# A change to a kernel

A Trainium2 kernel in raw Bass. Each change is traced through the code before it is run; then its result is given, and at the end why.

## The inputs

The reference program's inputs, by name, type and shape:

~~~text
x: float32 [8, 1024, 64]
adj: float32 [1024, 1024]
L0_gnn_H: float32 [1024, 64]
L0_gnn_W: float32 [64, 64]
L0_gnn_W_ind: float32 [64, 64]
L0_gnn_a_node: float32 [64]
L0_gnn_a_gn: float32 [64]
L0_gnn_a_ge: float32 [64]
L0_gnn_fcW: float32 [64, 128]
L0_gnn_fcb: float32 [128]
L0_gnn_av: float32 [128]
L1_gnn_node_embeddings: float32 [1024, 16]
L1_gnn_Wq: float32 [64, 64]
L1_gnn_bq: float32 [64]
L1_gnn_Wk: float32 [64, 64]
L1_gnn_bk: float32 [64]
L1_gnn_Wv: float32 [64, 64]
L2_gnn_embedding: float32 [1024, 16]
L2_gnn_weight: float32 [16, 3, 64, 64]
L2_gnn_bias: float32 [16, 64]
L3_gnn_net_params: float32 [8192]
~~~

## The kernel

This version passes the check below. Parts that the changes do not touch are left out, as marked.

~~~python
from contextlib import ExitStack
import concourse.bass as bass
from concourse import mybir
F32 = mybir.dt.float32
F32R = mybir.dt.float32r
BF16 = mybir.dt.bfloat16
I32 = mybir.dt.int32
ALU = mybir.AluOpType
ACT = mybir.ActivationFunctionType
AX = mybir.AxisListType
P = 128
B = 8
N = 1024
F = 64
E = 64
NT = N // P
BP = B // 2
BF = B * F
HALF = N // 2
D = 16
# ... lines 21 to 45 left out
W_BQ = W_V + P
W_BK = W_BQ + 1
W_EMB = W_BK + 1
W_L3 = W_EMB + NT * D
WW = W_L3 + 2 * P
def program(nc, x_nat, x_tr, adj_tr, h_nat, h_tr, consts, weights, w01, w2, emb_bias, out):
    ctx = ExitStack()
    with ctx:
        def sb(name, shape, dt=F32):
            return ctx.enter_context(nc.sbuf_tensor(name, shape, dt))
        stage_sems = []
        def sem(name):
            stage_sems.append(nc.alloc_semaphore(name))
            return stage_sems[-1]
# ... lines 60 to 63 left out
        PS = ctx.enter_context(nc.psum_tensor("PS", [P, 8, 512], F32))
# ... lines 65 to 67 left out
        WT = sb("WT", [P, WW])
        SLOT = NT * BF
# ... lines 70 to 86 left out
        def wt(at, n, rows=P):
            return WT[0:rows, at:at + n]
        def tile(t):
            return slice(t * P, (t + 1) * P)
        def groups(ap):
            return ap.rearrange("p (b f) -> p b f", f=F)
# ... lines 93 to 106 left out
        def norm_stats(dve, source, groups):
            for i in groups:
                ins = dve.bn_stats(LN_ST[:, i, :], source(i))
            link(dve, ins)
        def norm_scales(dve, n, at=0):
            g = slice(at, at + n)
            even, odd = LN_ST[:, g, 1], LN_ST[:, g, 4]
            a, b, v, m, y = (t[:, g] for t in (LN_A, LN_B, LN_V, LN_M, LN_Y))
            dve.tensor_tensor(m, even, odd, ALU.add)
            dve.tensor_tensor(v, LN_ST[:, g, 2], LN_ST[:, g, 5], ALU.add)
            link(dve, dve.tensor_tensor(a, even, odd, ALU.subtract))
            link(dve, dve.scalar_tensor_tensor(b, a, 16.0, a, ALU.mult, ALU.mult))
            dve.tensor_scalar(m, m, 0.5, None, ALU.mult)
            link(dve, dve.tensor_tensor(v, v, b, ALU.add))
            link(dve, dve.tensor_scalar(v, v, 1.0 / F, EPS, ALU.mult, ALU.add))
            link(dve, dve.tensor_scalar(a.bitcast(I32), v.bitcast(I32), 1, None, ALU.logical_shift_right))
            link(dve, dve.tensor_scalar(y.bitcast(I32), a.bitcast(I32), -1.0, float(0x5F3759DF), ALU.mult, ALU.add))
            for _ in range(3):
                link(dve, dve.scalar_tensor_tensor(a, v, -0.5, y, ALU.mult, ALU.mult))
                link(dve, dve.tensor_tensor(b, a, y, ALU.mult))
                link(dve, dve.scalar_tensor_tensor(y, b, 1.5, y, ALU.add, ALU.mult))
        def spread_feature(ap):
            return ap.unsqueeze(3).broadcast_to([ap.shape[0], ap.shape[1], ap.shape[2], F])
        def norm_apply(engine, x, n_at, tiles, graphs):
            def scale(t):
                return spread_feature(t[:, n_at:n_at + tiles * graphs].rearrange("p (t b) -> p t b", b=graphs))
            v = x.rearrange("p t (b f) -> p t b f", f=F)
            return (lambda: engine.tensor_tensor(v, v, scale(LN_M), ALU.subtract),
                    lambda: engine.tensor_tensor(v, v, scale(LN_Y), ALU.mult))
        def layer_norm(dve, group, n, last):
            norm_stats(dve, lambda i: group(i)[0], range(n))
            norm_scales(dve, n)
            for i in range(n):
                src, dst = group(i)
                ins = dve.tensor_scalar(dst, src, LN_M[:, i:i + 1], LN_Y[:, i:i + 1], ALU.subtract, ALU.mult)
            ins.then_inc(last, 1)
        def adjacent(pe, rest, t, acc, high, low):
            for m in range(NT):
                pe.matmul(acc, ADJH[:, m, tile(t)], high(m), start=(m == 0), stop=False, skip_group_check=True)
            with pe.If(rest > 0):
                for m in range(NT):
                    pe.matmul(acc, ADJL[:, m, tile(t)], high(m), start=False, stop=False, skip_group_check=True)
            for m in range(NT):
                ins = pe.matmul(acc, ADJH[:, m, tile(t)], low(m), start=False, stop=(m == NT - 1), skip_group_check=True)
# ... lines 151 to 154 left out
        XWH = rounded("XWH", 5 * SLOT, [P, NT, BF])
        XWL = rounded("XWL", 6 * SLOT, [P, NT, BF])
# ... lines 157 to 196 left out
        consts_in, weights_in, xT_in, x_in, hT_in, hN_in, one_ready = (
            sem(s) for s in ("consts_in", "weights_in", "xT_in", "x_in", "hT_in", "hN_in", "one_ready"))
        adj_in = [sem(f"adj_in{i}") for i in range(4)]
        adjh_ready, adjl_ready, rest_seen, rest_ready, xwh_ready = (
            sem(s) for s in ("adjh_ready", "adjl_ready", "rest_seen", "rest_ready", "xwh_ready"))
        h_ready, h_out, xw_ready, xw_out = sem("h_ready"), sem("h_out"), sem("xw_ready"), sem("xw_out")
        hT_ready, hT_outA, hT_outD = sem("hT_ready"), sem("hT_outA"), sem("hT_outD")
        mask_ready, degB_ready, eff_ready, rank_ready = sem("mask_ready"), sem("degB_ready"), sem("eff_ready"), sem("rank_ready")
        rank_done = sem("rank_done")
        s_ready, s_copied, s_out, ex_max, ex_done = sem("s_ready"), sem("s_copied"), sem("s_out"), sem("ex_max"), sem("ex_done")
        hg_ready, hg_out = sem("hg_ready"), sem("hg_out")
        ind_ready, ind_scale, ind_out = sem("ind_ready"), sem("ind_scale"), sem("ind_out")
        et_ready, et_outA, et_outD = sem("et_ready"), sem("et_outA"), sem("et_outD")
        rz_ready, agg_ready, agg_out, am_ready, aex_done, he_ready = (
            sem(s) for s in ("rz_ready", "agg_ready", "agg_out", "am_ready", "aex_done", "he_ready"))
        heT_ready, heT_out, fce_ready, the_done, se_ready, sm_ready, seB_ready, seB_out = (
            sem(s) for s in ("heT_ready", "heT_out", "fce_ready", "the_done", "se_ready", "sm_ready", "seB_ready", "seB_out"))
        zero_set, dstep, degT_ready, kq_ready, first_ready, sl = (
            sem(s) for s in ("zero_set", "dstep", "degT_ready", "kq_ready", "first_ready", "sl"))
        dn = [0]
        with nc.Block() as block:
# ... lines 218 to 238 left out
            def _(act):
                act.dma_start(CN[:, :], consts).then_inc(consts_in, 16)
                act.dma_start(WT[:, :], weights).then_inc(weights_in, 16)
# ... lines 242 to 244 left out
                def split_adj(t):
                    act.wait_ge(adj_in[t % 4], 16 * (t // 4 + 1))
                    act.activation(ADJH[:, t, :], RAW[:, t % 4, :], ACT.Copy).then_inc(adjh_ready, 1)
                for t in range(NT):
                    act.wait_ge(h_ready, t + 1)
                    act.activation(HP[:, t, :], PS[:, (2 * t) % 4, :], ACT.Copy, bias=1.0).then_inc(h_out, 1)
                    act.wait_ge(xw_ready, t + 1)
                    act.activation(XWH[:, t, :], PS[:, (2 * t + 1) % 4, :], ACT.Copy).then_inc(xwh_ready, 1)
                for q in range(BP):
                    act.wait_ge(hT_ready, 2 * q + 1)
                    act.activation(HT[:, q, 0:HALF], PS[:, 4 + (2 * q) % 4, :], ACT.Copy).then_inc(hT_outA, 1)
                    split_adj(q)
                for q in range(BP):
                    for half in range(2):
                        u = 2 * q + half
                        act.wait_ge(s_ready, u + 1)
                        act.activation(EX[:, q, half * HALF:(half + 1) * HALF], PS[:, 4 + u % 4, :],
                                       ACT.Copy).then_inc(s_copied, 1)
# ... lines 263 to 272 left out
                act.activation(HM[:, :, 0:B], PS[:, 0, 0:NT * B].rearrange("p (t b) -> p t b", b=B),
                               ACT.Copy, scale=0.5).then_inc(hg_out, 1)
                def industry_out(t):
                    act.wait_ge(ind_scale, t + 1)
                    act.activation(IND[:, t, :], PS[:, 2 + t % 2, :], ACT.Copy,
                                   scale=rdg[:, t:t + 1]).then_inc(ind_out, 1)
                for t in range(3):
                    industry_out(t)
                for q in range(BP):
                    act.wait_ge(et_ready, q + 1)
                    act.activation(ET[:, 0:4, q, :], PS[:, 4 + 2 * (q % 2), :].rearrange("p (t c) -> p t c", c=P),
                                   ACT.Copy).then_inc(et_outA, 1)
                act.wait_ge(agg_ready, 1)
                act.wait_ge(rz_ready, 1)
                for q in range(BP):
                    for par in range(2):
                        r = slice(64 * par, 64 * par + 64)
                        ins = act.activation(AG[r, q, :], PS[r, 4, q * P + 64 * par:q * P + 64 * par + 64],
                                             ACT.Copy, scale=rZ[r, q:q + 1])
# ... lines 292 to 297 left out
                act.activation(HET[:, :, :], PS[:, 5, 0:2 * P].rearrange("p (a c) -> p a c", c=P),
                               ACT.Copy).then_inc(heT_out, 1)
# ... lines 300 to 306 left out
                act.activation(SEB[:, :, :], PS[:, 5, :].rearrange("p (b e) -> p b e", e=E), ACT.Copy).then_inc(seB_out, 1)
                industry_out(7)
            @block.vector
            def _(dve):
# ... lines 311 to 320 left out
                dve.tensor_scalar(limT, maskT, BIG, NEG, ALU.mult, ALU.add).then_inc(mask_ready, 1)
# ... lines 322 to 334 left out
                for q in range(BP):
                    for half in range(2):
# ... lines 337 to 339 left out
                        ins = dve.scalar_tensor_tensor(EX[:, q, s], PS[:, 4 + u % 4, :], 0.2, EX[:, q, s],
                                                       ALU.mult, ALU.max).then_inc(s_out, 1)
# ... lines 342 to 344 left out
                    if q == 0:
                        dve.wait_ge(rank_ready, 1)
                        dve.wait_ge(eff_ready, 1)
                        for half in range(2):
                            s = slice(half * HALF, (half + 1) * HALF)
                            ins = dve.tensor_tensor(rankT[:, s], PS[:, 2 + half, :], effT[:, s], ALU.mult)
# ... lines 351 to 353 left out
                dve.tensor_scalar(limN, hN, BIG, NEG, ALU.mult, ALU.add)
                link(dve.tensor_reduce(degH[:, :], hN, AX.X, ALU.add))
                link(dve.tensor_scalar(none[:, :], degH[:, :], 0.0, None, ALU.is_equal))
                dve.tensor_scalar(low[:, :], none[:, :], BIG, -BIG, ALU.mult, ALU.add)
                dve.scalar_tensor_tensor(degE[:, :], none[:, :], float(E), degH[:, :], ALU.mult, ALU.add).then_inc(degT_ready, 1)
# ... lines 359 to 380 left out
                dve.tensor_reduce(kq[:, :], kst[:, :], AX.X, ALU.add).then_inc(kq_ready, 1)
                dve.wait_ge(agg_out, 1)
                link(dve.tensor_scalar(AGM[:, :, :], AG[:, :, :], -1.0, None, ALU.add))
                dve.wait_ge(aex_done, 1)
                link(dve.tensor_scalar(AEX[:, :, :], AEX[:, :, :], 1.0, -1.0, ALU.min, ALU.add))
                dve.tensor_tensor(HE[:, :, :], AEX[:, :, :], AGM[:, :, :], ALU.max).then_inc(he_ready, 1)
                link(dve.tensor_tensor(AGM[:, :, :], AGM[:, :, :],
                                       wt(W_GE, F).unsqueeze(1).broadcast_to([P, BP, F]), ALU.mult))
                link(dve.tensor_reduce(ae[:, :], AGM[:, :, :], AX.X, ALU.add))
                dve.wait_ge(zero_set, 4)
                for par in range(2):
                    r = slice(64 * par, 64 * par + 64)
                    dve.tensor_scalar(SM[r, par:B:2], ae[r, :], 0.5, None, ALU.mult)
# ... lines 394 to 404 left out
                dve.tensor_tensor(DG[:, :, :], CN[:, C_ID2:C_ID2 + E].unsqueeze(1).broadcast_to([P, B, E]),
                                  spread(SM[:, B:2 * B], E), ALU.mult).then_inc(sm_ready, 1)
# ... lines 407 to 415 left out
            def _(pe):
                pe.wait_ge(weights_in, 16)
                pe.wait_ge(xT_in, 16 * BP)
                for t in range(NT):
                    for which, at in ((0, W_H), (1, W_IND)):
                        if t >= 2:
                            pe.wait_ge(xw_out if which else h_out, t - 1)
                        for q in range(BP):
                            ins = pe.matmul(PS[:, (2 * t + which) % 4, tile(q)], XT[:, q, tile(t)], wt(at, P),
# ... lines 425 to 528 left out
        AGH = rounded("AGH", 6 * SLOT + SLOTS * P, [P, BF])
        AGL = rounded("AGL", 6 * SLOT + SLOTS * P + BF, [P, BF])
# ... lines 531 to 538 left out
        S0 = arena[:, 0:SLOTS * BF].rearrange("p (s c) -> p s c", c=BF)
        S1 = arena[:, SLOTS * BF:SLOT].rearrange("p (s c) -> p s c", c=BF)
        POOLED = 2
        PE_MIXED = 3
        sel_ready, small_ready, gath_ready, ts_ready, lg_ready, th_ready, xc_ready, be_ready, cc_ready = (
            sem(s) for s in ("sel_ready", "small_ready", "gath_ready", "ts_ready", "lg_ready", "th_ready",
                             "xc_ready", "be_ready", "cc_ready"))
        d_ready, m_ready, z_ready, e_ready, t_ready, wp_ready, wd_ready, zd_ready, acc_done, g_done, zq_step, z_init, agh_ready, agl_ready = (
            sem(s) for s in ("d_ready", "m_ready", "z_ready", "e_ready", "t_ready", "wp_ready", "wd_ready",
# ... lines 548 to 550 left out
        with nc.Block() as block:
# ... lines 552 to 557 left out
            def _(pe):
# ... lines 559 to 572 left out
                for t in range(NT):
                    acc = PS[:, 5 + t % 2, :]
                    if t >= 2:
                        pe.wait_ge(g_done, t - 1)
                    pe.matmul(acc, zero16[:, 0:P], zero16[:, :], start=True, stop=False, skip_group_check=True)
                    with pe.Fori(first[t], first[t + 1]) as j:
# ... lines 579 to 584 left out
                        for s in range(SLOTS):
# ... lines 586 to 589 left out
                            pe.matmul(acc, ident, S0[:, s, :], start=False, stop=True,
# ... lines 591 to 593 left out
            def _(dve):
# ... lines 595 to 599 left out
                def small(j, tile_at):
                    dve.wait_ge(small_ready, j + 1)
                    dve.tensor_tensor(TS[:, :, :], PS[:, 4, 0:SLOTS * 17].rearrange("p (s c) -> p s c", c=17),
                                      HM[:, bass.ds(tile_at, 1), :].broadcast_to([P, SLOTS, 17]), ALU.add).then_inc(ts_ready, 1)
# ... lines 604 to 611 left out
                for t in range(NT):
# ... lines 613 to 616 left out
                    with dve.Fori(first[t], first[t + 1]) as j:
                        k = nc.s_assert_within(SLOTS * (j - first[t]), 0, E - SLOTS, skip_runtime_bounds_check_because=
                                               "a tile takes at most E / SLOTS turns")
                        if t + 1 < NT:
                            more = nc.s_assert_within(j + 1 < first[t + 1], 0, 1, skip_runtime_bounds_check_because="a comparison")
                            k_next = nc.s_assert_within((k + SLOTS) * more, 0, E, skip_runtime_bounds_check_because=
                                                        "k is at most E - SLOTS")
                            t_next = nc.s_assert_within(t + 1 - more, t, t + 1, skip_runtime_bounds_check_because="more is 0 or 1")
# ... lines 625 to 630 left out
                        def mixed(s):
                            dve.wait_ge(m_ready, SLOTS * j + (s + 1))
                            dve.tensor_tensor(S0[:, s, :], S0[:, s, :], PS[:, s, :], ALU.add).then_inc(zd_ready, 1)
# ... lines 634 to 638 left out
                        def weigh(s):
                            dve.wait_ge(t_ready, SLOTS * j + (s + 1))
                            dve.tensor_tensor(groups(S0[:, s, :]), groups(S0[:, s, :]), spread(CC[:, s, :]),
                                              ALU.mult).then_inc(wd_ready, 1)
                        elu(0)
                        dve.wait_ge(cc_ready, j + 1)
                        dve.tensor_reduce(ZQ[:, :], CC[:, :, :].rearrange("p s b -> p b s"), AX.X, ALU.add).then_inc(zq_step, 1)
                        elu(1)
                        dve.wait_ge(zq_step, 2 * j + 1)
                        dve.tensor_tensor(ZN[:, t % 2, :], ZN[:, t % 2, :], ZQ[:, :], ALU.add).then_inc(zq_step, 1)
# ... lines 649 to 658 left out
            def _(act):
                first = first_turns(act)
                act.activation(AGH[:, :], AGBD[:, :, :].rearrange("p b f -> p (b f)"), ACT.Copy).then_inc(agh_ready, 1)
                def small(j):
# ... lines 663 to 667 left out
                    act.activation(BE[:, :, :], TH[:, :, :], ACT.Copy, scale=0.5, bias=0.5).then_inc(be_ready, 1)
                small(0)
                for t in range(NT):
# ... lines 671 to 680 left out
                    for b in range(B):
                        c = slice(b * F, (b + 1) * F)
                        ins = act.activation(GN[:, t, c], PS[:, 5 + t % 2, c], ACT.Copy, bias=-1.0, scale=ZN[:, t % 2, b:b + 1])
                    ins.then_inc(g_done, 1)
            @block.gpsimd
            def _(pool):
                first = first_turns(pool)
                for t in range(NT):
                    with pool.Fori(first[t], first[t + 1]) as j:
                        pool.wait_ge(be_ready, j + 1)
                        for s in range(SLOTS):
                            pool.wait_ge(d_ready, SLOTS * j + (s + 1))
                            if s == 1:
                                pool.wait_ge(xc_ready, j + 1)
                                pool.tensor_tensor(CC[:, :, :], XC[:, :, :], TS[:, :, 16:17].broadcast_to([P, SLOTS, B]),
                                                   ALU.mult).then_inc(cc_ready, 1)
                            pool.tensor_tensor(groups(S0[:, s, :]), groups(S0[:, s, :]), spread(BE[:, s, :]),
                                               ALU.mult).then_inc(m_ready, 1)
                        pool.wait_ge(cc_ready, j + 1)
                        for s in range(POOLED):
                            pool.wait_ge(t_ready, SLOTS * j + (s + 1))
                            pool.tensor_tensor(groups(S0[:, s, :]), groups(S0[:, s, :]), spread(CC[:, s, :]),
                                               ALU.mult).then_inc(wp_ready, 1)
# ... lines 704 to 708 left out
        th_diff, gT_r, iT_r, gT_o, iT_o, fc_ready, tn_done, av_done, kap_ready, gx_ready, kap_scaled, ig_scaled, ig_ready = (
            sem(s) for s in ("th_diff", "gT_r", "iT_r", "gT_o", "iT_o", "fc_ready", "tn_done", "av_done", "kap_ready",
                             "gx_ready", "kap_scaled", "ig_scaled", "ig_ready"))
        xr_ready, x1_scales, x1_centredP, x1_centredD, x1_doneP, x1_doneD = (
            sem(s) for s in ("xr_ready", "x1_scales", "x1_centredP", "x1_centredD", "x1_doneP", "x1_doneD"))
        def x1_norm(engine, q, half):
            c = slice(4 * half, 4 * half + 4)
            return norm_apply(engine, X1[:, c, tile(q)], 2 * NT * q + 8 * half, 4, 2)
        with nc.Block() as block:
            @block.vector
            def _(dve):
# ... lines 720 to 725 left out
                for q in range(BP):
# ... lines 727 to 730 left out
                    dve.tensor_scalar(KP[:, q, :, :], KP[:, q, :, :], 0.5, 0.5, ALU.mult, ALU.add).then_inc(kap_scaled, 1)
# ... lines 732 to 734 left out
                    dve.tensor_tensor(v, v, spread_feature(KP[:, q, :, :]), ALU.mult).then_inc(ig_scaled, 1)
                    dve.wait_ge(ig_scaled, q + 1)
                    dve.wait_ge(gx_ready, q + 1)
                    dve.tensor_tensor(x, x, GN[:, :, tile(q)], ALU.add).then_inc(xr_ready, 1)
                    dve.wait_ge(xr_ready, q + 1)
                    first = 2 * NT * q
                    norm_stats(dve, lambda i: X1[:, (i - first) // 2, (2 * q + i % 2) * F:(2 * q + i % 2 + 1) * F],
# ... lines 742 to 744 left out
                    norm_scales(dve, 2 * NT, first)
                    dve.nop().then_inc(x1_scales, 1)
                    centre, scale = x1_norm(dve, q, 1)
                    centre().then_inc(x1_centredD, 1)
                    dve.wait_ge(x1_centredD, q + 1)
                    scale().then_inc(x1_doneD, 1)
            @block.gpsimd
            def _(pool):
                def apply_norm(q):
                    centre, scale = x1_norm(pool, q, 0)
                    pool.wait_ge(x1_scales, q + 1)
                    centre().then_inc(x1_centredP, 1)
                    pool.wait_ge(x1_centredP, q + 1)
                    scale().then_inc(x1_doneP, 1)
                for q in range(BP):
# ... lines 760 to 763 left out
                    pool.tensor_tensor(GN[:, :, tile(q)], GN[:, :, tile(q)], XN[:, :, tile(q)], ALU.add).then_inc(gx_ready, 1)
                    if q >= 2:
                        apply_norm(q - 2)
                apply_norm(BP - 2)
                apply_norm(BP - 1)
            @block.scalar
            def _(act):
                def features_out(q):
                    for ready, dst, bank, done in ((gT_r, q % 2, 0, gT_o), (iT_r, 2 + q % 2, 2, iT_o)):
# ... lines 773 to 775 left out
                        act.activation(FT[:, dst, :], PS[:, bank:bank + 2, :].rearrange("p a c -> p (a c)"), ACT.Copy).then_inc(done, 1)
                def kappa(q):
                    act.wait_ge(av_done, 2 * q + 2)
                    act.activation(KP[:, q, :, :], PS[:, 7, q * 2 * NT:(q + 1) * 2 * NT].rearrange("p (t b) -> p t b", b=2), ACT.Tanh,
                                   scale=0.5).then_inc(kap_ready, 1)
# ... lines 781 to 795 left out
            def _(pe):
# ... lines 797 to 817 left out
                def score(b):
                    pe.wait_ge(th_diff, b + 1)
                    for t in range(NT):
                        at = b // 2 * 2 * NT + 2 * t + b % 2
                        ins = pe.matmul(PS[:, 7, at:at + 1], TNH[:, (2 * b + 1) % 4, tile(t)], wt(W_AV, 1), start=True, stop=True)
# ... lines 823 to 833 left out
        VH = rounded("VH", 5 * SLOT, [P, NT, BF])
        VL = rounded("VL", 6 * SLOT, [P, NT, BF])
# ... lines 836 to 838 left out
        KS = [rounded(f"KS{i}", (4 + i) * SLOT, [P, N]) for i in range(2)]
        QH = [rounded(f"QH{i}", (4 + i) * SLOT + N, [P, N]) for i in range(2)]
        QL = [rounded(f"QL{i}", (4 + i) * SLOT + 2 * N, [P, N]) for i in range(2)]
# ... lines 842 to 850 left out
        xT1_ready, xT1_outA, xT1_outD, v_ready, v_h, v_out, av1_ready, av1_outA, av1_outD = (
            sem(s) for s in ("xT1_ready", "xT1_outA", "xT1_outD", "v_ready", "v_h", "v_out", "av1_ready", "av1_outA", "av1_outD"))
        k_ready, k_h, k_out, q_ready, q_h, q_out, s1_ready, max_ready, p_ready, eh_ready, el_ready = (
            sem(s) for s in ("k_ready", "k_h", "k_out", "q_ready", "q_h", "q_out", "s1_ready", "max_ready", "p_ready",
                             "eh_ready", "el_ready"))
        rz1_ready, avn_h, avn_ready, pv_done, o_copied, oT_ready, o_sum, o_out, norm_ready, centred, x2_done = (
            sem(s) for s in ("rz1_ready", "avn_h", "avn_ready", "pv_done", "o_copied", "oT_ready", "o_sum", "o_out",
# ... lines 858 to 860 left out
        with nc.Block() as block:
            @block.tensor
            def _(pe):
# ... lines 864 to 883 left out
                def project(b, at, ready, freed, n):
                    if n:
                        pe.wait_ge(freed, n)
                    for half in range(2):
                        ins = pe.matmul(PS[:, 4 + half, :], wt(at + (b % 2) * P, P), X1T[:, b // 2, half * HALF:(half + 1) * HALF],
                                        start=True, stop=True)
                    ins.then_inc(ready, 1)
                def scores(i):
# ... lines 892 to 897 left out
                    for half in range(2):
                        c = slice(half * HALF, (half + 1) * HALF)
                        acc = PS[:, 2 * (i % 2) + half, :]
                        pe.matmul(acc, KS[b % 2][:, tile(m)], QH[b % 2][:, c], start=True, stop=False)
                        ins = pe.matmul(acc, KS[b % 2][:, tile(m)], QL[b % 2][:, c], start=False, stop=True)
                    ins.then_inc(s1_ready, 1)
                def values(i):
# ... lines 905 to 910 left out
                    for half in range(2):
                        c = slice(half * HALF, (half + 1) * HALF)
                        acc = PS[:, 6 + half, :]
                        pe.matmul(acc, AVN[:, i % RING, :], EH[i % RING][:, c], start=(m == 0), stop=False)
                        ins = pe.matmul(acc, AVN[:, i % RING, :], EL[i % RING][:, c], start=False, stop=(m == NT - 1))
# ... lines 916 to 942 left out
            def _(act):
                for t in range(0, NT, 2):
                    act.wait_ge(xT1_ready, t + 1)
                    act.activation(X1T[:, :, tile(t)], PS[:, t % 4, :].rearrange("p (q c) -> p q c", c=P), ACT.Copy).then_inc(xT1_outA, 1)
                for t in range(NT):
                    act.wait_ge(v_ready, t + 1)
                    act.activation(VH[:, t, :], PS[:, 4 + t % 2, :], ACT.Copy).then_inc(v_h, 1)
                for t in range(0, NT, 2):
                    act.wait_ge(av1_ready, t + 1)
                    act.activation(AV[:, t, :], PS[:, 4, :], ACT.Copy).then_inc(av1_outA, 1)
                def high(b, ready, dst, at, done):
# ... lines 954 to 956 left out
                    act.activation(dst[b % 2][:, :], PS[:, 4:6, :].rearrange("p a c -> p (a c)"), ACT.Identity,
                                   bias=wt(at, 1)).then_inc(done, 1)
                def sums_out(act, b):
# ... lines 960 to 962 left out
                    act.activation(EF[:, RING, :], PS[:, 6:8, :].rearrange("p a c -> p (a c)"), ACT.Copy).then_inc(o_copied, 1)
# ... lines 964 to 966 left out
                for i in range(TURNS):
# ... lines 968 to 977 left out
                    act.activation(EH[i % RING], EF[:, i % RING, :], ACT.Copy).then_inc(eh_ready, 1)
# ... lines 979 to 986 left out
            def _(pool):
                def apply_norm(q, k):
                    half, x = k % 2, X1[:, (k % 2) * 4:(k % 2) * 4 + 4, tile(q)]
                    centre, scale = norm_apply(pool, x, 2 * NT * q + 8 * half, 4, 2)
                    if k < 2:
                        pool.wait_ge(norm_ready, q + 1)
                        centre().then_inc(centred, 1)
                    else:
                        pool.wait_ge(centred, 2 * q + half + 1)
                        scale().then_inc(x2_done, 1)
                for i in range(TURNS):
# ... lines 998 to 1002 left out
                    if b % 2 == 1 and b >= 3 and m < 4:
                        apply_norm(b // 2 - 1, m)
                for k in range(4):
                    apply_norm(BP - 1, k)
            @block.vector
            def _(dve):
# ... lines 1009 to 1019 left out
                def low(b, w):
                    if w == 0:
                        dve.wait_ge(k_h, b + 1)
                        r, dst, src, at, done = slice(64, 128), KS[b % 2], KS[b % 2], W_BK, k_out
                    else:
                        dve.wait_ge(q_h, b + 1)
                        r, dst, src, at, done = slice(0, 128), QL[b % 2], QH[b % 2], W_BQ, q_out
                    dve.scalar_tensor_tensor(dst[r, :], PS[r, 4:6, :].rearrange("p a c -> p (a c)"), WT[r, at:at + 1],
                                             bits(src[r, :]), ALU.add, ALU.subtract).then_inc(done, 1)
                def scaled_values(i):
# ... lines 1030 to 1036 left out
                    dve.tensor_scalar(AVN[:, i % RING, 0:F], av, RZ[:, i:i + 1], None, ALU.mult).then_inc(avn_h, 1)
                    dve.wait_ge(avn_h, i + 1)
                    dve.scalar_tensor_tensor(AVN[:, i % RING, F:2 * F], av, RZ[:, i:i + 1], bits(AVN[:, i % RING, 0:F]),
                                             ALU.mult, ALU.subtract).then_inc(avn_ready, 1)
                def residual(b):
                    dve.wait_ge(oT_ready, b + 1)
                    dve.tensor_reduce(SUMT[:, :, :], PS[:, 4:6, :].rearrange("p a (t k f) -> p (a t) f k", k=2, f=F), AX.X,
                                      ALU.add).then_inc(o_sum, 1)
                def statistics(b):
                    x2b = X1[:, :, b * F:(b + 1) * F]
                    dve.wait_ge(o_sum, b + 1)
                    dve.scalar_tensor_tensor(x2b, SUMT[:, :, :], 0.0, x2b, ALU.max, ALU.add).then_inc(o_out, 1)
                    dve.wait_ge(o_out, b + 1)
                    norm_stats(dve, lambda i: X1[:, i // 2 % NT, b * F:(b + 1) * F], range(NT * (b - b % 2) + b % 2, NT * (b - b % 2) + 2 * NT, 2))
                def norm_pair(q):
                    norm_scales(dve, 2 * NT, 2 * NT * q)
                    dve.nop().then_inc(norm_ready, 1)
# ... lines 1054 to 1067 left out
                    if m == 5 and 1 <= b < B:
                        residual(b - 1)
                    if m == 6 and 1 <= b < B:
                        statistics(b - 1)
                    if m == 7 and b % 2 == 0 and 2 <= b < B:
                        norm_pair(b // 2 - 1)
                residual(B - 1)
                statistics(B - 1)
                norm_pair(BP - 1)
        X2 = node_major(3)
        XA = node_major(4)
        XX = sb("XX", [P, B, 2, F])
        ZH = rounded("ZH", 5 * SLOT, [P, NT, BF])
        ZL = rounded("ZL", 6 * SLOT, [P, NT, BF])
        XG = node_major(1)
        X3 = node_major(0)
        W01F = arena[:, 0:D * F]
        W2F = arena[:, D * F:2 * D * F]
        EB = arena[0:D, 2 * D * F:2 * D * F + N + F]
        WH = rounded("WH", 2 * SLOT, [P, 2, D * F])
        WL = rounded("WL", 2 * SLOT + 2 * D * F, [P, 2, D * F])
        KH = rounded("KH", 5 * SLOT, [P, 2, B, P])
        KL = rounded("KL", 5 * SLOT + 2 * B * P, [P, 2, B, P])
        GK = rounded("GK", 6 * SLOT, [P, 2, B, P])
        GS = arena[:, 6 * SLOT + 2 * B * P:7 * SLOT].rearrange("p (r b k f) -> p r b k f", r=2, k=2, f=F)
        BO = SUMT[:, :, :]
        w_in, wh_ready, wl_ready, eb_ready, bo_ready, bo_out, init_done = (
            sem(s) for s in ("w_in", "wh_ready", "wl_ready", "eb_ready", "bo_ready", "bo_out", "init_done"))
        z_h, z_l, a1_ready, a1_outA, a1_outD, a2_ready, a2_out = (
# ... lines 1097 to 1104 stand in the diff
        def turn_round(t):
            return rounds.index((t, None))
        def product_round(t, j):
            return rounds.index((t, j))
        with nc.Block() as block:
            @block.sync
            def _(sp):
                sp.dma_start(W01F, w01).then_inc(w_in, 16)
                sp.dma_start(W2F, w2).then_inc(w_in, 16)
                sp.dma_start(EB, emb_bias).then_inc(w_in, 16)
            @block.gpsimd
            def _(pool):
                pool.wait_ge(w_in, 48)
                for k, w in ((0, W01F), (1, W2F)):
                    pool.tensor_copy(WH[:, k, :], w).then_inc(wh_ready, 1)
                pool.wait_ge(wh_ready, 2)
                for k, w in ((0, W01F), (1, W2F)):
                    pool.tensor_tensor(WL[:, k, :], w, bits(WH[:, k, :]), ALU.subtract).then_inc(wl_ready, 1)
                pool.wait_ge(bo_out, 1)
                pool.wait_ge(wl_ready, 2)
                for t in range(NT):
                    pool.tensor_tensor(groups(X3[:, t, :]), groups(X2[:, t, :]),
# ... lines 1127 to 1139 stand in the diff
                    act.activation(ZH[:, t, :], X2[:, t, :], ACT.Copy).then_inc(z_h, 1)
                act.wait_ge(bo_ready, 1)
                act.activation(BO[:, :, :], PS[:, 7, :].rearrange("p (t f) -> p t f", f=F), ACT.Copy).then_inc(bo_out, 1)
                for t in range(0, NT, 2):
                    act.wait_ge(a1_ready, t + 1)
                    act.activation(XA[:, t, :], PS[:, t % 2, :], ACT.Copy).then_inc(a1_outA, 1)
                act.wait_ge(a1_ready, NT)
                act.wait_ge(a1_outA, 4)
                act.wait_ge(a1_outD, 4)
                for t in range(NT):
                    act.activation(ZH[:, t, :], XA[:, t, :], ACT.Copy).then_inc(z_h, 1)
                act.wait_ge(a2_ready, NT)
                def high_parts(t):
                    if t >= 2:
# ... lines 1154 to 1161 stand in the diff
                        if t >= 2:
                            act.wait_ge(y_ready, 4 * (t - 1))
                        act.activation(KH[:, t % 2, 4 * h:4 * h + 4, :], PS[:, at + h, :].rearrange("p (b c) -> p b c", c=P),
                                       ACT.Copy).then_inc(k2_h, 1)
                    if t + 1 < NT:
                        high_parts(t + 1)
                    for h in range(2):
# ... lines 1169 to 1174 stand in the diff
                    dve.wait_ge(z_h, t + 1)
                    dve.tensor_tensor(ZL[:, t, :], X2[:, t, :], bits(ZH[:, t, :]), ALU.subtract).then_inc(z_l, 1)
                for t in range(1, NT, 2):
                    dve.wait_ge(a1_ready, t + 1)
                    dve.tensor_copy(XA[:, t, :], PS[:, t % 2, :]).then_inc(a1_outD, 1)
                dve.wait_ge(a1_outA, 4)
                for t in range(NT):
                    dve.wait_ge(z_h, NT + t + 1)
                    dve.tensor_tensor(ZL[:, t, :], XA[:, t, :], bits(ZH[:, t, :]), ALU.subtract).then_inc(z_l, 1)
                for t in range(NT):
                    dve.wait_ge(a2_ready, t + 1)
                    dve.scalar_tensor_tensor(XG[:, t, :], PS[:, 2 + t % 2, :], 2.0, X2[:, t, :],
                                             ALU.mult, ALU.subtract).then_inc(a2_out, 1)
                def low_parts(t):
                    at = 4 * (turn_round(t) % 2)
                    for h in range(2):
                        dve.wait_ge(k2_h, 2 * t + h + 1)
                        dve.tensor_tensor(KL[:, t % 2, 4 * h:4 * h + 4, :], PS[:, at + h, :].rearrange("p (b c) -> p b c", c=P),
                                          bits(KH[:, t % 2, 4 * h:4 * h + 4, :]), ALU.subtract).then_inc(k2_l, 1)
# ... lines 1194 to 1216 stand in the diff
                pe.wait_ge(w_in, 48)
                for t in range(NT):
                    ins = pe.matmul(PS[:, 7, t * F:(t + 1) * F], EB[:, tile(t)], EB[:, N:N + F], start=True, stop=True)
                ins.then_inc(bo_ready, 1)
                pe.wait_ge(z_l, NT)
                for t in range(NT):
                    if t >= 2:
                        pe.wait_ge(a1_outD if t % 2 else a1_outA, t // 2)
                    adjacent(pe, rest, t, PS[:, t % 2, :], lambda m: ZH[:, m, :], lambda m: ZL[:, m, :]).then_inc(a1_ready, 1)
                pe.wait_ge(z_l, 2 * NT)
                for t in range(NT):
                    if t >= 2:
                        pe.wait_ge(a2_out, t - 1)
                    adjacent(pe, rest, t, PS[:, 2 + t % 2, :], lambda m: ZH[:, m, :], lambda m: ZL[:, m, :]).then_inc(a2_ready, 1)
                pe.wait_ge(a2_out, NT)
                pe.wait_ge(bo_out, 1)
                def banks_free(rnd):
                    if rnd < 2:
                        return
                    t, j = rounds[rnd - 2]
                    if j is None:
# ... lines 1238 to 1244 stand in the diff
                    pe.wait_ge(xx_ready, 2 * t + 2)
                    for b in range(B):
                        ins = pe.transpose(PS[:, at + b // 4, tile(b % 4)], XX[:, b, :, :].rearrange("p k f -> p (k f)"), ident)
                    ins.then_inc(kT_ready, 1)
                    pe.wait_ge(gs_l, t + 1)
                    for b in range(B):
                        ins = pe.transpose(PS[:, at + 2 + b // 4, tile(b % 4)], GS[:, t % 2, b, :, :].rearrange("p k f -> p (k f)"), ident)
                    ins.then_inc(gT_ready, 1)
                def products(t, j):
                    g, dh = j // 2, j % 2
                    at = 4 * (product_round(t, j) % 2)
                    banks_free(product_round(t, j))
                    pe.wait_ge(k2_l, 2 * t + g + 1)
                    pe.wait_ge(g2_out, 2 * t + g + 1)
                    c = slice(dh * DH * F, (dh + 1) * DH * F)
                    r = t % 2
                    for i in range(4):
                        b, acc = 4 * g + i, PS[:, at + i, :]
                        pe.matmul(acc, KH[:, r, b, :], WH[:, 0, c], start=True, stop=False)
                        pe.matmul(acc, KH[:, r, b, :], WL[:, 0, c], start=False, stop=False)
                        pe.matmul(acc, KL[:, r, b, :], WH[:, 0, c], start=False, stop=False)
                        pe.matmul(acc, GK[:, r, b, :], WH[:, 1, c], start=False, stop=False)
                        ins = pe.matmul(acc, GK[:, r, b, :], WL[:, 1, c], start=False, stop=True)
                    ins.then_inc(y_ready, 1)
                pe.wait_ge(wl_ready, 2)
                for t, j in rounds:
                    if j is None:
                        turn(t)
                    else:
                        products(t, j)
        NH = rounded("NH", 5 * SLOT, [P, NT, BF])
        NL = rounded("NL", 6 * SLOT, [P, NT, BF])
        LT = feature_major(1)
        X4 = node_major(2)
        n_h, n_l, lt_ready, lt_outA, lt_outD, z_r, z1_h, z1_l, z2_out, x4_done, stored = (
            sem(s) for s in ("n_h", "n_l", "lt_ready", "lt_outA", "lt_outD", "z_r", "z1_h", "z1_l", "z2_out", "x4_done", "stored"))
        NB = 2 * BP
        with nc.Block() as block:
# ... lines 1283 to 1289 left out
            def _(pe):
                rest = pe.value_load(has_rest[0:1, 0:1], min_val=0, max_val=1)
                def spread_nodes(u):
# ... lines 1293 to 1295 left out
                    for half in range(2):
                        c = slice(half * HALF, (half + 1) * HALF)
                        acc = PS[:, 2 * (u % 2) + half, :]
                        if u >= 2:
                            pe.wait_ge(lt_outD if half else lt_outA, u - 1)
                        for m in range(NT):
                            if u == 0:
                                pe.wait_ge(n_h, m + 1)
                            pe.matmul(acc, NH[:, m, tile(q)], ADJH[:, m, c], start=(m == 0), stop=False, skip_group_check=True)
                        with pe.If(rest > 0):
                            for m in range(NT):
                                pe.matmul(acc, NH[:, m, tile(q)], ADJL[:, m, c], start=False, stop=False, skip_group_check=True)
                        for m in range(NT):
                            if u == 0:
                                pe.wait_ge(n_l, m + 1)
                            ins = pe.matmul(acc, NL[:, m, tile(q)], ADJH[:, m, c], start=False, stop=(m == NT - 1), skip_group_check=True)
# ... lines 1312 to 1332 left out
            def _(act):
                for t in range(NT):
                    act.activation(NH[:, t, :], X3[:, t, :], ACT.Copy).then_inc(n_h, 1)
                def lt_copy(u):
                    act.wait_ge(lt_ready, 2 * u + 1)
                    act.activation(LT[:, u % 4, 0:HALF], PS[:, 2 * (u % 2), :], ACT.Copy).then_inc(lt_outA, 1)
# ... lines 1339 to 1346 left out
            def _(dve):
                for t in range(NT):
                    dve.wait_ge(n_h, t + 1)
                    dve.tensor_tensor(NL[:, t, :], X3[:, t, :], bits(NH[:, t, :]), ALU.subtract).then_inc(n_l, 1)
# ... lines 1351 to 1354 left out
                for u in range(NB):
# ... lines 1356 to 1361 left out
                    else:
                        q = u - BP
                        dve.wait_ge(z_r, u + 1)
                        dve.scalar_tensor_tensor(X4[:, :, tile(q)], product(u), 0.0, X3[:, :, tile(q)],
                                                 ALU.max, ALU.add).then_inc(z2_out, 1)
                        dve.wait_ge(z2_out, q + 1)
                        for par in range(2):
                            b = 2 * q + par
                            layer_norm(dve, lambda i: (X4[:, i, b * F:(b + 1) * F],) * 2, NT, x4_done)
def kernel(**inputs):
# ... lines 1372 to 1374 left out
    a = {k: np.asarray(v) for k, v in inputs.items()}
# ... lines 1376 to 1385 left out
    def diagonal(at, w):
        n = w.shape[1]
        weights[0:64, at:at + n] = w
        weights[64:128, at + n:at + 2 * n] = w
    def twice(at, w):
        weights[0:64, at:at + w.shape[1]] = w
        weights[64:128, at:at + w.shape[1]] = w
# ... lines 1393 to 1401 left out
    for at, w in ((W_Q, a["L1_gnn_Wq"]), (W_K, a["L1_gnn_Wk"])):
        weights[0:64, at:at + P] = np.concatenate([w, w], 1)
        weights[64:128, at + P:at + 2 * P] = np.concatenate([w, w], 1)
# ... lines 1405 to 1407 left out
    weights[:, W_EMB:W_EMB + NT * D] = a["L2_gnn_embedding"].reshape(NT, P, D).transpose(1, 0, 2).reshape(P, NT * D)
# ... lines 1409 to 1411 left out
    w = a["L2_gnn_weight"].transpose(1, 2, 0, 3).reshape(3, F, D * F)
    arrays = {
# ... lines 1414 to 1420 left out
        "in_w01": np.ascontiguousarray(w[0:2].reshape(2 * F, D * F)),
# ... lines 1422 to 1430 left out
~~~

## The check

Each version is built for the chip and then run in the instruction-level simulator with its race detector on. The run must end, and the outputs must be finite and agree with the reference within bounds. A version can fail by a data race, a semaphore race, a deadlock, NaN or inf, wrong values, a read of memory that it has not written, or a refusal by the build. The simulator fills memory that was never written with NaN and refuses most reads of bytes that still belong to an earlier tile. The race detector takes semaphore waits and drains, with what follows from them, as order. Queue order serves between TensorE's matmuls and transposes, except in the row-tile case below; on another engine it does not order a compute instruction's write after an earlier compute instruction's read, whatever the distance. It also counts as data races, when nothing orders them, two engines on one PSUM bank and 32-partition quadrant, reads included; two matmuls from different row tiles of one tiling mode into one bank and quadrant; and two Pool instructions in which different Q7 cores both read or both write the same 16 partitions, the cores being counted from each operand's start partition. A wait on an engine's compute instruction covers its earlier compute instructions. Most reads of SBUF or PSUM bytes last written under another tensor's name are refused, padding included.

## Change 1, to the kernel above

~~~diff
--- before.py
+++ after.py
@@ -1097,8 +1097,12 @@
             sem(s) for s in ("z_h", "z_l", "a1_ready", "a1_outA", "a1_outD", "a2_ready", "a2_out"))
         kT_ready, k2_h, k2_l, gs_h, gs_l, gT_ready, g2_out, y_ready, acc_step, x3_done = (
             sem(s) for s in ("kT_ready", "k2_h", "k2_l", "gs_h", "gs_l", "gT_ready", "g2_out", "y_ready", "acc_step", "x3_done"))
-        xx_ready = sem("xx_ready")
+        xx_ready, sy_ready, sy_added, x3_sum, x3_scales, x3_centred = (
+            sem(s) for s in ("xx_ready", "sy_ready", "sy_added", "x3_sum", "x3_scales", "x3_centred"))
         DH = 8
+        DS = 2
+        YD = sb("YD", [P, BF])
+        SY = sb("SY", [P, 4, 4 * F])
         rounds = [(0, None)]
         for t in range(NT):
             rounds += [(t, 0), (t, 1)] + ([(t + 1, None)] if t + 1 < NT else []) + [(t, 2), (t, 3)]
@@ -1127,13 +1131,34 @@
                                        BO[:, t:t + 1, :].broadcast_to([P, B, F]), ALU.add).then_inc(init_done, 1)
                 pool.wait_ge(a1_outA, 4)
                 pool.wait_ge(a1_outD, 4)
-                for t in range(NT):
+                def inputs(t):
                     if t >= 1:
                         pool.wait_ge(kT_ready, t)
                     pool.tensor_copy(XX[:, :, 0, :], groups(X2[:, t, :])).then_inc(xx_ready, 1)
                     pool.tensor_copy(XX[:, :, 1, :], groups(XA[:, t, :])).then_inc(xx_ready, 1)
                     pool.wait_ge(gs_h, t + 1)
                     pool.tensor_tensor(GS[:, t % 2, :, 1, :], groups(XG[:, t, :]), GS[:, t % 2, :, 0, :], ALU.subtract).then_inc(gs_l, 1)
+                def apply_norm(t):
+                    centre, scale = norm_apply(pool, X3[:, t:t + 1, :], B * t, 1, B)
+                    pool.wait_ge(x3_scales, t + 1)
+                    centre().then_inc(x3_centred, 1)
+                    pool.wait_ge(x3_centred, t + 1)
+                    scale().then_inc(x3_done, 1)
+                inputs(0)
+                for t in range(NT):
+                    for j in range(4):
+                        x = X3[:, t, (j // 2) * 4 * F:(j // 2 + 1) * 4 * F]
+                        for d in range(DS):
+                            n = DS * (4 * t + j) + d
+                            pool.wait_ge(sy_ready, n + 1)
+                            if n:
+                                pool.wait_ge(sy_added, n)
+                            pool.tensor_tensor(x, x, SY[:, n % 4, :], ALU.add).then_inc(sy_added, 1)
+                        if j == 0 and t + 1 < NT:
+                            inputs(t + 1)
+                    if t >= 1:
+                        apply_norm(t - 1)
+                apply_norm(NT - 1)
             @block.scalar
             def _(act):
                 for t in range(NT):
@@ -1154,8 +1179,7 @@
                         act.wait_ge(gT_ready, t - 1)
                     act.wait_ge(a2_out, t + 1)
                     act.activation(GS[:, t % 2, :, 0, :].bitcast(F32R), groups(XG[:, t, :]), ACT.Copy).then_inc(gs_h, 1)
-                high_parts(0)
-                for t in range(NT):
+                def turned(t):
                     at = 4 * (turn_round(t) % 2)
                     for h in range(2):
                         act.wait_ge(kT_ready, t + 1)
@@ -1169,6 +1193,22 @@
                         act.wait_ge(gT_ready, t + 1)
                         act.activation(GK[:, t % 2, 4 * h:4 * h + 4, :], PS[:, at + 2 + h, :].rearrange("p (b c) -> p b c", c=P),
                                        ACT.Copy).then_inc(g2_out, 1)
+                def scaled(t, j):
+                    at = 4 * (product_round(t, j) % 2)
+                    act.wait_ge(y_ready, 4 * t + j + 1)
+                    for d in range(DH - DS, DH):
+                        n = DS * (4 * t + j) + d - (DH - DS)
+                        if n >= 4:
+                            act.wait_ge(sy_added, n - 3)
+                        e = W_EMB + t * D + (j % 2) * DH + d
+                        act.activation(groups(SY[:, n % 4, :]), PS[:, at:at + 4, d * F:(d + 1) * F], ACT.Copy,
+                                       scale=WT[:, e:e + 1]).then_inc(sy_ready, 1)
+                high_parts(0)
+                for t, j in rounds:
+                    if j is None:
+                        turned(t)
+                    else:
+                        scaled(t, j)
             @block.vector
             def _(dve):
                 for t in range(NT):
@@ -1194,23 +1234,32 @@
                 low_parts(0)
                 steps = 0
                 for t in range(NT):
-                    dve.wait_ge(init_done, t + 1)
+                    if t >= 1:
+                        dve.wait_ge(x3_sum, t)
                     for j in range(4):
                         if j == 2 and t + 1 < NT:
                             low_parts(t + 1)
                         g, dh = j // 2, j % 2
-                        acc = groups(X3[:, t, g * 4 * F:(g + 1) * 4 * F])
+                        acc = groups(YD[:, g * 4 * F:(g + 1) * 4 * F])
                         at = 4 * (product_round(t, j) % 2)
                         dve.wait_ge(y_ready, 4 * t + j + 1)
-                        for d in range(DH):
+                        for d in range(DH - DS):
                             e = W_EMB + t * D + dh * DH + d
-                            if steps:
+                            y = PS[:, at:at + 4, d * F:(d + 1) * F]
+                            if dh == 0 and d == 0:
+                                ins = dve.tensor_scalar(acc, y, WT[:, e:e + 1], None, ALU.mult)
+                            else:
                                 dve.wait_ge(acc_step, steps)
-                            dve.scalar_tensor_tensor(acc, PS[:, at:at + 4, d * F:(d + 1) * F], WT[:, e:e + 1], acc,
-                                                     ALU.mult, ALU.add).then_inc(acc_step, 1)
+                                ins = dve.scalar_tensor_tensor(acc, y, WT[:, e:e + 1], acc, ALU.mult, ALU.add)
+                            ins.then_inc(acc_step, 1)
                             steps += 1
                     dve.wait_ge(acc_step, steps)
-                    layer_norm(dve, lambda i: (X3[:, t, i * F:(i + 1) * F],) * 2, B, x3_done)
+                    dve.wait_ge(sy_added, DS * 4 * (t + 1))
+                    dve.tensor_tensor(X3[:, t, :], X3[:, t, :], YD[:, :], ALU.add).then_inc(x3_sum, 1)
+                    dve.wait_ge(x3_sum, t + 1)
+                    norm_stats(dve, lambda i: X3[:, t, (i - B * t) * F:(i - B * t + 1) * F], range(B * t, B * t + B))
+                    norm_scales(dve, B, B * t)
+                    dve.nop().then_inc(x3_scales, 1)
             @block.tensor
             def _(pe):
                 rest = pe.value_load(has_rest[0:1, 0:1], min_val=0, max_val=1)
@@ -1238,7 +1287,8 @@
                         pe.wait_ge(k2_l, 2 * t + 2)
                         pe.wait_ge(g2_out, 2 * t + 2)
                     else:
-                        pe.wait_ge(acc_step, DH * (4 * t + j + 1))
+                        pe.wait_ge(acc_step, (DH - DS) * (4 * t + j + 1))
+                        pe.wait_ge(sy_ready, DS * (4 * t + j + 1))
                 def turn(t):
                     at = 4 * (turn_round(t) % 2)
                     banks_free(turn_round(t))
~~~

### Trace

**Step 1. Inventory, in diff order.**
- Declarations: semaphores `sy_ready, sy_added, x3_sum, x3_scales, x3_centred`; `DS = 2`; `YD` [128, 512] fp32 and `SY` [128, 4, 256] fp32.
- Pool: the loop body becomes `inputs(t)`. New are `apply_norm(t)` on `X3`, the LN columns B*t onward, and adds of `SY[:, n % 4, :]` into halves of `X3[:, t, :]`.
- Scalar: the turn body becomes `turned(t)`. New is `scaled(t, j)`, which reads `PS[:, at:at + 4, d*F:(d+1)*F]` for d = 6, 7 and writes `SY`. The loop now follows `rounds`.
- Vector: the `init_done` wait goes, products accumulate in `YD` for d = 0..5, then `X3 += YD`, statistics and scales.
- TensorE: `banks_free` waits for `acc_step` at 6 per round and `sy_ready` at 2 per round.

**Step 2. Declarations.** `YD` takes 2048 bytes per partition and `SY` 4096. The total cannot be formed from the printed lines. The semaphore total cannot be formed either.

**Step 3. Can the Pool loop deadlock against ScalarE?** `rounds` is (0,-), (0,0), (0,1), (1,-), (0,2), (0,3), (1,0), (1,1), (2,-), and so on. Pool runs `inputs(0)`, then adds n = 0, 1, then `inputs(1)`, which needs `kT_ready` 1 and `gs_h` 2. ScalarE issues `high_parts(1)` inside `turned(0)`, so `gs_h` 2 precedes `scaled(0, 0)`. `turned(1)` needs `kT_ready` 2, which needs `xx_ready` 4 from `inputs(1)`; that follows adds 0 and 1, fed by `scaled(0, 0)`. A middle trip: `turned(2)` needs `inputs(2)`, after adds 8 and 9, fed by `scaled(1, 0)`, which comes earlier in `rounds`. The `apply_norm(0)` call comes only after tile 1's adds and waits for `x3_scales` 1. VectorE gives that after `sy_added` 8, which tile 0 supplies. At the end `apply_norm(7)` waits for scales 8, after `sy_added` 64. No cycle shows.

**Step 4. Ring of `SY`.** For n = 4, `act.wait_ge(sy_added, n - 3)` asks for 1, meaning add 0 has read slot 0. For n = 63 it asks for 60, and add 59 used slot 3, as 63 does. Pool waits for `sy_ready` n + 1 before each read. The ring is ordered both ways.

**Step 5. Does the first Pool add read `X3` before Pool's own initial write has landed?** For n = 0 there is no wait on `init_done`, and the Trainium skill's GPSIMD page says consecutive Pool instructions are no barrier between Q7 cores. However, TensorE's turn waits for `xx_ready` 2, incremented by Pool copies issued after all eight initial writes. From there the order runs through `kT_ready`, `k2_h`, `k2_l`, `y_ready` 1 and `sy_ready` 1 back to Pool. A wait on an engine's compute instruction covers its earlier compute instructions, so that chain orders the write. Later adds also wait for `sy_added` n. VectorE's read of `X3` follows `dve.wait_ge(sy_added, DS * 4 * (t + 1))`, which inherits the same chain and replaces the removed `init_done` wait.

**Step 6. `YD`.** The first access to each half is `tensor_scalar` when dh == 0 and d == 0 (j = 0 and j = 2), so nothing unwritten is read. The following instruction waits for `acc_step`. For t >= 1, `dve.wait_ge(x3_sum, t)` orders the overwrite after the previous read. Steps per round are 6, matching `(DH - DS) * (4 * t + j + 1)`: 6 for (0, 0), 192 for (7, 3).

**Step 7. TensorE reuse of banks.** Round (1,-) has index 3, so `banks_free` looks at (0, 0) and waits for `acc_step` 6 and `sy_ready` 2. Both readers of those banks are then done. Round (0, 3), index 5, looks at (1,-) and waits for `k2_l` 4 and `g2_out` 4, given by `turned(1)` and `low_parts(1)` before either engine's work on (0, 3). TensorE is ordered after both readers.

**Step 8. Are the two readers ordered against each other?** Product round (0, 0) has index 1, so at = 4. TensorE fills banks 4 to 7, one graph per bank, 512 columns each, and raises `y_ready` to 1.
- ScalarE: `act.wait_ge(y_ready, 4 * t + j + 1)`, value 1, then reads `PS[:, 4:8, 384:448]` and `PS[:, 4:8, 448:512]`.
- VectorE: `dve.wait_ge(y_ready, 4 * t + j + 1)`, value 1, then reads `PS[:, 4:8, 0:64]` through `PS[:, 4:8, 320:384]`.

The columns are disjoint, but every one of these instructions touches banks 4, 5, 6 and 7 on all four quadrants. The Trainium skill's PSUM page states that two different engines on one bank and quadrant collide, reads against reads included and disjoint columns included.

Could another semaphore separate them? For n = 0 to 3 ScalarE has no `sy_added` wait, and VectorE in j = 0 waits only for `acc_step`, its own count. VectorE waits for `sy_added` only after all four rounds of the tile, and ScalarE never waits for `acc_step`. `k2_h` and `g2_out` concern earlier work. Nothing orders the pair in either direction. The kernel elsewhere does separate such readers: `low_parts` waits for `k2_h` before reading the bank ScalarE copied.

**Step 9. Same place on later trips.** Round (0, 1) has index 2 and uses banks 0 to 3, with both engines released by `y_ready` 2. Round (7, 3) repeats it with `y_ready` 32. `sy_added` orders ScalarE only after Pool, whose adds do not depend on the current VectorE reads. The conflict exists in all 32 product rounds.

**Step 10. Norm and operands.** `norm_stats` uses groups 8t to 8t+7, up to 63; `LN_Y` and `LN_M` are read by Pool after `x3_scales`, in columns VectorE does not rewrite. `nop().then_inc` follows linked final scales; the definition of the nested `link` is left out. Pool operands are all SBUF. The ScalarE output [128, 4, 64] matches its PSUM input, and its scale is a [128, 1] slice of `WT`. No refusal shows.

**Step 11. Weighing.** Values, ring and progress hold on the printed lines. The unordered ScalarE and VectorE reads of one set of PSUM banks are met first at round (0, 0), on every schedule as missing order, and probably overlap in time too. The forecast is a data race in the form of a PSUM bank conflict; the unseen space total remains a small alternative.

Verdict before the run: it fails with a data race (chance of passing: 4 in 100).

### Result

The version failed with a data race.

~~~text
PsumBankConflict: PSUM bank conflict (core 0): Activation READ(PS) and the earlier DVE READ(PS) both use PSUM bank 4, partitions 0-31, and nothing orders them: the earlier instruction is DVE instruction #1085 and engine Activation is only synchronized with DVE instructions through #1083.
Prior Instruction I-7709 : DVE TensorScalarPtr wait:S[y_ready]>=1 out=[dt.float32@YD_set:[[512, 128], [1, 256]]] in=[dt.float32@PS_set+2048:[[4096, 128], [512, 4], [1, 64]], dt.float32@WT_set+1350:[[1734, 128], [1, 1]]] op0=AluOpType.mult reverse0=False op1=AluOpType.bypass reverse1=False apply_transpose=False is_tensor_scalar_addr=False is_scalar_tensor_tensor=False is_tensor_tensor_scan=False negate_second_output=False  update:S[acc_step]++1
Current Instruction I-7404 : ACT Activation wait:S[y_ready]>=1 out=[dt.float32@SY_set:[[1024, 128], [1, 256]]] in=[dt.float32@PS_set+2432:[[4096, 128], [512, 4], [1, 64]], 0, dt.float32@WT_set+1356:[[1734, 128], [1, 1]], 0] func=ActivationFunctionType.Copy  update:S[sy_ready]++1
~~~

## Trying a fix

Step 8 found this fault. In round (0, 0), `y_ready` 1 releases both the VectorE multiply at offset 2048 and the ScalarE copy at offset 2432, which is bank 4, column 384. The repair must order the pair. A VectorE wait on `sy_ready` covers all 32 rounds and leaves ScalarE free to run ahead.

~~~diff
--- before.py
+++ after.py
@@ -1244,4 +1244,5 @@
                         at = 4 * (product_round(t, j) % 2)
                         dve.wait_ge(y_ready, 4 * t + j + 1)
+                        dve.wait_ge(sy_ready, DS * (4 * t + j + 1))
                         for d in range(DH - DS):
                             e = W_EMB + t * D + dh * DH + d
~~~

Each round's two ScalarE reads now complete before VectorE's six; `banks_free` orders refills after both. The new risk is a cycle. ScalarE's `sy_added` waits concern adds of earlier rounds, and Pool's intervening `apply_norm(t - 2)` needs only scales already finished two tiles back. `low_parts(t + 1)` still precedes round (t, 2), so TensorE can reach (t, 3). The final count is 64. A fault hidden behind this early stop remains the main doubt. Chance of passing: 88 in 100.

The patched version passed the check.

The run confirms that VectorE's wait for `sy_ready` closes the conflict in the check and brings no deadlock; the patched version was not run on a chip. It cures the fault: as each of these reads spans all four banks of its round, any order must keep one engine's reads of a round off the other's. Given up is their overlap within a round. VectorE already waited for Pool at the end of each tile; from the third product round on, its reads now also wait for earlier Pool adds, through ScalarE's `sy_added` waits. The `sy_ready` wait in `banks_free` is now implied by `acc_step`.

## Why change 1 failed

The rule is the one that step 8 takes from the Trainium skill's PSUM page: order is owed per bank and quadrant between engines, for reads too. Before the change VectorE was the only reader of the products in these banks, so `y_ready` ahead of it and `acc_step` behind it were enough.

On a chip. A chip would be harmed too whenever the reads overlap in time. The Trainium skill's PSUM page reports `PSUM_COLLISION` for ScalarE reads against VectorE reads, disjoint columns included, with wrong data returned. This kernel on a chip: not run.

The trace in hindsight. The forecast before the first run was right, and step 8 decided it. Recounted and holding: `acc_step` 6 and 192, `sy_added` 60 for n = 63, 64 at the end, `y_ready` 32, round indices 1, 2, 3 and 5.

Step 9's claim for all 32 rounds follows from the code, though the message shows only the first. Step 2 left the space and semaphore totals open, and step 10 rested on the left-out definition of `link`. The patched version keeps the same buffers and semaphores, so its pass settles these doubts for the check. It also bears out steps 3 to 7, with one more wait on VectorE.

To carry over. When a change lets a second engine access a PSUM bank and quadrant that another engine uses, check for a wait, or a chain of waits, that orders the two engines' accesses against each other. A shared wait on the producer and disjoint columns do not separate reads of one bank and quadrant.
